# A change to a kernel

A Trainium2 kernel in raw Bass. Each change is traced through the code before it is run; then its result is given, and at the end why.

## The inputs

The reference program's inputs, by name, type and shape:

~~~text
x: float32 [2, 1024, 256]
ctx_1024: float32 [2, 77, 256]
L0_attn_ln_w: float32 [256]
L0_attn_ln_b: float32 [256]
L0_attn_in_proj_w: float32 [1160, 256]
L0_attn_conv_w: float32 [640, 1, 4]
L0_attn_conv_b: float32 [640]
L0_attn_dt_bias: float32 [8]
L0_attn_A_log: float32 [8]
L0_attn_D_skip: float32 [8]
L0_attn_norm_w: float32 [512]
L0_attn_out_proj_w: float32 [256, 512]
L0_ffn_gate_w: float32 [64, 256]
L0_ffn_gate_b: float32 [64]
L0_ffn_w1: float32 [64, 176, 256]
L0_ffn_w2: float32 [64, 256, 176]
L0_ffn_w3: float32 [64, 176, 256]
L0_ffn_ws1: float32 [352, 256]
L0_ffn_ws2: float32 [256, 352]
L0_ffn_ws3: float32 [352, 256]
~~~

## The kernel

This version passes the check below. Parts that the changes do not touch are left out, as marked.

~~~python
from contextlib import ExitStack
import numpy as np
import concourse.bass as bass
from concourse import mybir
F32 = mybir.dt.float32
I32 = mybir.dt.int32
U32 = mybir.dt.uint32
BF16 = mybir.dt.bfloat16
ALU = mybir.AluOpType
ACT = mybir.ActivationFunctionType
AX = mybir.AxisListType
P = 128
TOKENS, D = 2048, 256
SEQ = 1024
KD = D // P
TILES = 4
GROUP = TILES * P
GROUPS = TOKENS // GROUP
INNER, STATE, HEADS, HEAD = 512, 64, 8, 64
CONV_DIM, TAPS = INNER + 2 * STATE, 4
CB = CONV_DIM // P
PROJ = 2 * INNER + 2 * STATE + HEADS
CTX = 77
EXPERTS, TOP, CAP, FF = 64, 6, 128, 176
# ... lines 25 to 27 left out
RING, BUF = 8, 4
FIRST, DEEP = TOP, 6
# ... lines 30 to 32 left out
LAST = GROUPS - 1
# ... lines 34 to 39 left out
C_ID, C_LE, C_LT, C_ONE, C_IOTA, C_TOK, C_CARRY, C_PART, C_KEY = 0, 128, 256, 384, 512, 576, 592, 596, 600
C_ALL = C_KEY + EXPERTS
KEY = 2 * EXPERTS * CAP
def constants():
    c = np.zeros((P, C_ALL), np.float32)
    i = np.arange(P)
# ... lines 46 to 49 left out
    c[:, C_IOTA:C_IOTA + EXPERTS] = np.arange(EXPERTS)[None, :]
    c[:, C_TOK:C_TOK + TOKENS // P] = i[:, None] + P * np.arange(TOKENS // P)[None, :]
    c[:, C_CARRY:C_CARRY + GROUPS] = (np.arange(GROUPS) * GROUP % SEQ != 0)[None, :]
# ... lines 53 to 62 stand in the diff
    def of(self, g, k=None):
        return (g * self.per + (self.per if k is None else k)) * self.unit
# ... lines 65 to 76 stand in the diff
    TH = TILES * HEADS
    FILLS = 2 * TILES + 2 * TILES + 1
    LIST = FIRST + EXPERTS + RING
    FULL_GROUPS = 2
    SAFE = FULL_GROUPS * GROUP
    with ExitStack() as ctx:
        def sb(name, shape, dt=F32):
            return ctx.enter_context(nc.sbuf_tensor(name, shape, dt))
        def signal(name, per, unit=1, ahead=0):
            return Signal(nc, ctx, name, per, unit, ahead)
        bank = [ctx.enter_context(nc.psum_tensor(f"bank{i}", [P, 512], F32)) for i in range(8)]
        A, B, C, DD = bank[0:2], bank[2:4], bank[4:6], bank[6:8]
        cs = sb("cs", [P, C_ALL])
        ident, le, lt, ones = (cs[:, c:c + P] for c in (C_ID, C_LE, C_LT, C_ONE))
# ... lines 91 to 97 stand in the diff
        conv_b_s = sb("conv_b_s", [P, CB])
        rows8_s = sb("rows8_s", [P, 2, HEADS])
        neg_a = sb("neg_a", [P, HEADS])
        skip_w_s = sb("skip_w_s", [P, INNER // P])
        skip_diag = sb("skip_diag", [P, INNER // P, P])
        norm_w_s = sb("norm_w_s", [P, INNER // P])
        w_out_s = sb("w_out_s", [P, INNER // P, D])
        gate_s = sb("gate_s", [P, KD, EXPERTS])
# ... lines 106 to 124 left out
        dt_v, dt_abs, dt_u, dt_den, dt_s, dt_q, dt_p, dt_relu = (
            sb(f"dt_{n}", [P, TH]) for n in ("v", "abs", "u", "den", "s", "q", "p", "relu"))
        dt = sb("dt", [P, TILES, HEADS])
        a_s = sb("a_s", [P, TILES, HEADS])
# ... lines 129 to 131 left out
        cum = sb("cum", [P, TILES, HEADS])
        to_end = sb("to_end", [P, TILES, HEADS])
# ... lines 134 to 142 stand in the diff
        state = sb("state", [2 * STATE, TILES + 1, WIDE])
        y_off = sb("y_off", [P, TILES, INNER])
# ... lines 145 to 148 left out
        x1 = sb("x1", [P, TILES, D])
# ... lines 150 to 165 left out
        counts = sb("counts", [P, TILES + 1, EXPERTS], BF16)
# ... lines 167 to 172 left out
        e_num = sb("e_num", [EXPERTS, 6])
        e_hot = sb("e_hot", [EXPERTS, EXPERTS])
        f_hot = sb("f_hot", [EXPERTS, FIRST])
        e_blank = sb("e_blank", [1, RING])
        e_list_i = sb("e_list_i", [1, LIST + 1], I32)
# ... lines 178 to 195 left out
        yo = over(zs, 0, [P, RING, D])
        def up_weights(q, k, n):
            lo = k * W_UP + n * P
            return w_ring[q][:, lo:lo + (P if n < 2 else W_UP - 2 * P)]
# ... lines 200 to 206 stand in the diff
        s_second = signal("s_second", TILES, 16)
        s_zero = signal("s_zero", 4)
# ... lines 209 to 238 left out
        s_xs = signal("s_xs", TILES)
        s_btok = signal("s_btok", 1)
# ... lines 241 to 253 stand in the diff
        m_y = signal("m_y", TILES)
        m_off = signal("m_off", 2 * TILES)
# ... lines 256 to 287 left out
        s_elg = signal("s_elg", TILES)
# ... lines 289 to 295 left out
        m_rank = signal("m_rank", TILES)
        s_fits = signal("s_fits", 2 * TILES)
# ... lines 298 to 308 left out
        m_cnt = signal("m_cnt", 3)
        s_elist = signal("s_elist", 5)
# ... lines 311 to 330 left out
        def per_head(ap):
            return ap.rearrange("p (h c) -> p h c", h=HEADS)
        def half_heads(ap):
            return ap.rearrange("p (h c) -> p h c", h=HALF)
        def half_bank(banks, t):
            return banks[t // 2][:, t % 2 * D:(t % 2 + 1) * D]
        def score(t):
            return C[t // 2][:, t % 2 * P:t % 2 * P + CTX]
# ... lines 339 to 345 stand in the diff
            for g in range(LAST):
                scan(g)
                tail_and_front(g, g + 1)
            finale(LAST)
        def turned(g, t):
            return (DD if g == LAST and t < 2 else B)[t % 2]
# ... lines 352 to 355 left out
        def pair_end(t):
            return t // 2 * 2 + 2
# ... lines 358 to 364 left out
            def of(self, sig, back=0):
                n = self.j + 1 - back
                return n * sig.per * sig.unit if self.turn is None else (self.turn * RING + n) * (sig.per * sig.unit)
# ... lines 368 to 397 left out
        def _(sp):
# ... lines 399 to 404 left out
            load_x(0)
            sp.dma_start(cs[:], cst).then_inc(s_const.sem, 16)
# ... lines 407 to 413 stand in the diff
            sp.dma_start(ws3_s[:], ws3).then_inc(s_shared.sem, 16)
            for n, (lo, hi) in enumerate(SB):
                sp.dma_start(ws2_s[0:hi - lo, n, :], ws2[lo:hi, :]).then_inc(s_shared.sem, 16)
            def fill_rows(lo, hi):
                sp.dma_start(rows_dram[lo * CAP:hi * CAP].rearrange("(n p) w -> p n w", p=P),
                             blank[:].unsqueeze(1).to_broadcast([P, hi - lo, ROW])).then_inc(s_table.sem, 16)
            def fill_sum(lo, hi):
                sp.dma_start(acc[lo * P:hi * P].rearrange("(n p) d -> p n d", p=P),
                             blank[:, 0:D].unsqueeze(1).to_broadcast([P, hi - lo, D])).then_inc(s_second.sem, 16)
            def move_c(g):
                sp.wait_ge(s_conv.sem, s_conv.of(g))
                if g:
                    sp.wait_ge(m_g.sem, m_g.of(g - 1))
# ... lines 427 to 432 stand in the diff
            def scan(g):
# ... lines 434 to 437 left out
                sp.dma_start(ctx_s[:], ctx_in[g]).then_inc(ctx_loaded.sem, 16)
                sp.dma_start(ctx_t_s[:], ctx_t[g]).then_inc(ctx_loaded.sem, 16)
                if g:
# ... lines 441 to 454 stand in the diff
                if g == 0:
# ... lines 456 to 462 left out
                if g == 1:
# ... lines 464 to 470 stand in the diff
            def entry(at):
# ... lines 472 to 479 left out
            sp.wait_ge(m_y.sem, m_y.of(LAST))
            for q in range(FIRST):
                load_expert(q, full[q])
            sp.wait_ge(t_yg.sem, t_yg.of(LAST))
            sp.wait_ge(s_sumsq.sem, s_sumsq.of(LAST))
# ... lines 485 to 488 left out
            sp.wait_ge(s_elist.sem, s_elist.of(0))
# ... lines 490 to 531 left out
        def _(pool):
# ... lines 533 to 623 left out
            def add_early(step):
                rows, index, b = yo[:, step.slot(), :], tab_s[:, step.slot(), :], step.odd()
# ... lines 626 to 673 left out
            def add_rows(step):
                rows, index, b = yo[:, step.slot(-1), :], tab_s[:, step.slot(-1), :], step.odd(-1)
# ... lines 676 to 697 left out
        def _(act):
            act.wait_ge(s_early.sem, s_early.of(0))
            act.activation(neg_a[:], rows8_s[:, 1, :], ACT.Exp).then_inc(s_exp_a.sem, 1)
            def channels(g):
                for t in range(TILES):
# ... lines 703 to 705 left out
                    for k in range(KD):
                        ins = act.activation(xnt[:, k, t * P:(t + 1) * P], DD[t % 2][:, k * P:(k + 1) * P],
# ... lines 708 to 730 left out
            def token_major(g):
                for t in range(TILES):
# ... lines 733 to 735 left out
                    act.activation(xs[:, t, :], DD[t % 2][:], ACT.Copy).then_inc(s_xs.sem, 1)
# ... lines 737 to 739 left out
                act.activation(b_tok[:].rearrange("p t n -> p (t n)"), C[0][:, 0:TILES * STATE], ACT.Copy).then_inc(s_btok.sem, 1)
# ... lines 741 to 751 left out
            def scan(g):
# ... lines 753 to 756 left out
                for half in range(2):
                    side = slice(half * STATE, (half + 1) * STATE)
# ... lines 759 to 769 stand in the diff
                        act.wait_ge(s_drop.sem, s_drop.of(g, 2 * t + half + 1))
                        pair = m_s[:, t, half * (HEADS // 2):(half + 1) * (HEADS // 2), :]
                        act.activation(pair, pair, ACT.Exp, scale=-1.0).then_inc(s_decay.sem, 1)
# ... lines 773 to 784 left out
            def rows_to_score(g, tiles=ALL):
                for t in tiles:
# ... lines 787 to 789 left out
                    act.activation(xl_t[:, t % 2].rearrange("p k c -> p (k c)"), turned(g, t)[:, 0:D], ACT.Copy).then_inc(s_xlt.sem, 1)
# ... lines 791 to 900 left out
        def _(dve):
# ... lines 902 to 961 left out
            def dt_after(g):
                dve.wait_ge(s_u.sem, s_u.of(g))
                dve.tensor_scalar(dt_den[:], dt_u[:], 2.0, None, ALU.add).then_inc(s_sq.sem, 1)
                dve.wait_ge(s_sq.sem, s_sq.of(g, 1))
                dve.reciprocal(dt_den[:], dt_den[:]).then_inc(s_sq.sem, 1)
                dve.wait_ge(s_sq.sem, s_sq.of(g, 2))
                dve.tensor_tensor(dt_s[:], dt_u[:], dt_den[:], ALU.mult).then_inc(s_sq.sem, 1)
                dve.wait_ge(s_sq.sem, s_sq.of(g, 3))
                dve.tensor_tensor(dt_q[:], dt_s[:], dt_s[:], ALU.mult).then_inc(s_sq.sem, 1)
                dve.wait_ge(s_sq.sem, s_sq.of(g))
                dve.tensor_scalar(dt_p[:], dt_q[:], ATANH[0], None, ALU.mult).then_inc(s_poly.sem, 1)
                for n, c in enumerate(ATANH[1:]):
                    dve.wait_ge(s_poly.sem, s_poly.of(g, n + 1))
                    dve.scalar_tensor_tensor(out=dt_p[:], in0=dt_p[:], scalar=c, in1=dt_q[:],
                                             op0=ALU.add, op1=ALU.mult).then_inc(s_poly.sem, 1)
                dve.wait_ge(s_poly.sem, s_poly.of(g, len(ATANH)))
                dve.scalar_tensor_tensor(out=dt_p[:], in0=dt_p[:], scalar=1.0, in1=dt_s[:],
                                         op0=ALU.add, op1=ALU.mult).then_inc(s_poly.sem, 1)
                dve.wait_ge(s_poly.sem, s_poly.of(g))
                dve.wait_ge(s_dtv.sem, s_dtv.of(g))
                dve.scalar_tensor_tensor(out=dt[:].rearrange(flat), in0=dt_p[:], scalar=2.0,
                                         in1=dt_relu[:], op0=ALU.mult, op1=ALU.add).then_inc(s_dt.sem, 1)
                dve.wait_ge(s_dt.sem, s_dt.of(g, 1))
                if g == 0:
                    dve.wait_ge(s_wout.sem, s_wout.of(0))
                dve.tensor_tensor(a_s[:], dt[:], neg_a[:].unsqueeze(1).to_broadcast([P, TILES, HEADS]),
                                  ALU.mult).then_inc(s_dt.sem, 1)
# ... lines 989 to 995 left out
            def front(g):
# ... lines 997 to 1001 left out
                dve.wait_ge(s_weights.sem, s_weights.of(0))
# ... lines 1003 to 1007 left out
                for c in range(INNER // P):
                    dve.tensor_scalar(skip_diag[:, c, :], ident, skip_w_s[:, c:c + 1], None, ALU.mult).then_inc(s_diag.sem, 1)
                dve.tensor_copy(lt_b[:], lt).then_inc(s_small.sem, 1)
                dve.tensor_copy(ones_b[:], ones).then_inc(s_small.sem, 1)
# ... lines 1012 to 1014 left out
                first_apply(1)
# ... lines 1016 to 1043 stand in the diff
                if g * GROUP % SEQ == 0:
                    dve.memset(state[:, 0, :], 0.0).then_inc(s_state.sem, 1)
# ... lines 1046 to 1048 left out
                dve.tensor_tensor(gm[:], C[0][:].rearrange("p (t l) -> p t l", t=TILES),
                                  le.unsqueeze(1).to_broadcast([P, TILES, P]), ALU.mult).then_inc(s_gm.sem, 1)
                dve.wait_ge(s_gm.sem, s_gm.of(g))
                inputs(g)
            def masked_decay(g, t):
                dve.wait_ge(s_decay.sem, s_decay.of(g, 2 * t + 2))
                dve.tensor_tensor(m_s[:, t], m_s[:, t],
                                  gm[:, t, :].unsqueeze(1).to_broadcast([P, HEADS, P]), ALU.mult).then_inc(s_m.sem, 1)
            def next_state(g, t):
                dve.wait_ge(m_state.sem, m_state.of(g, 2 * t + 2))
                dve.wait_ge(s_sdec.sem, s_sdec.of(g, t + 1))
                dve.tensor_tensor(state[:, t + 1, :], C[1][:, 0:WIDE], state[:, t + 1, :], ALU.add).then_inc(s_state.sem, 1)
# ... lines 1061 to 1140 left out
            def choose(g, tiles=ALL):
# ... lines 1142 to 1164 left out
                if tiles[0] == 0:
                    if g:
                        dve.wait_ge(s_counts.sem, s_counts.of(g - 1))
                    dve.tensor_copy(counts[:, 0, :], counts[:, TILES, :]).then_inc(s_counts.sem, 1)
                for t in tiles:
                    dve.wait_ge(s_chosen.sem, s_chosen.of(g, t + 1))
                    dve.wait_ge(s_counts.sem, s_counts.of(g, t + 1))
                    dve.tensor_tensor(counts[:, t + 1, :], counts[:, t, :], chosen[:, t, :], ALU.add).then_inc(s_counts.sem, 1)
            def shared_mult(g, n):
                lo, hi = SB[n]
                dve.wait_ge(m_s3.sem, m_s3.of(g, n + 1))
                dve.wait_ge(s_hs.sem, s_hs.of(g, n + 1))
                dve.tensor_tensor(hs[0:hi - lo, n, :], shared_banks(g, n)[1][0:hi - lo, :], hs[0:hi - lo, n, :],
# ... lines 1178 to 1185 stand in the diff
                                             in1=cs[:, C_KEY:C_KEY + EXPERTS], op0=ALU.mult, op1=ALU.add).then_inc(s_fits.sem, 1)
                for t in tiles:
                    dve.wait_ge(s_fits.sem, s_fits.of(g, 2 * t + 2))
# ... lines 1189 to 1192 left out
                for t in tiles:
                    dve.wait_ge(s_order.sem, s_order.of(g, t + 1))
                    dve.tensor_scalar(slot_i[:, g % 2, t, :], top_key[:, t, :], -1.0, float(KEY), ALU.mult, ALU.add).then_inc(s_slot.sem, 1)
            def layer_out(g, tiles):
                for t in tiles:
# ... lines 1198 to 1201 left out
                    dve.tensor_tensor(o_s[:, t, :], half_bank(C, t % 2), x2[:, t, :], ALU.add).then_inc(s_o.sem, 1)
            active, e_rank = e_num[:, 1:2], e_num[:, 2:3]
            is_full, f_rank, is_early = e_num[:, 3:4], e_num[:, 4:5], e_num[:, 5:6]
            def full_flags():
                dve.wait_ge(m_full.sem, m_full.of(0, 1))
                dve.tensor_scalar(is_full, C[1][0:EXPERTS, 0:1], float(CAP), None, ALU.is_ge).then_inc(s_full.sem, 1)
            def full_order():
                dve.wait_ge(m_full.sem, m_full.of(0, 2))
                dve.tensor_copy(f_rank, C[1][0:EXPERTS, 1:2]).then_inc(s_full.sem, 1)
                dve.wait_ge(s_full.sem, s_full.of(0, 2))
                dve.tensor_scalar(is_early, f_rank, float(FIRST), is_full, ALU.is_lt, ALU.mult).then_inc(s_full.sem, 1)
                dve.tensor_scalar(f_hot[:], cs[0:EXPERTS, C_IOTA:C_IOTA + FIRST], f_rank, is_full,
                                  ALU.is_equal, ALU.mult).then_inc(s_full.sem, 1)
            def full_list():
                dve.wait_ge(m_full.sem, m_full.of(0, 3))
                dve.tensor_scalar(e_list_i[:, 0:FIRST], C[1][0:1, 0:FIRST], float(EXPERTS), None, ALU.add).then_inc(s_full.sem, 1)
# ... lines 1218 to 1235 stand in the diff
                conv_taps(f, 0)
                conv_taps(f, 1)
# ... lines 1238 to 1248 left out
                if g + 2 < GROUPS:
                    first_apply(g + 2)
                conv_taps(f, 3)
# ... lines 1252 to 1263 stand in the diff
                dve.wait_ge(xb_in[q].sem, step.round(xb_in[q]))
                dve.tensor_copy(weight[:, q:q + 1], xb[q][:, bass.ds(e + D, 1)]).then_inc(s_wt.sem, 1)
# ... lines 1266 to 1355 left out
            dve.wait_ge(s_elist.sem, s_elist.of(0))
# ... lines 1357 to 1359 left out
        def _(pe):
            def blocks(src, dst, n):
                for k in range(n):
                    ins = pe.transpose(dst[:, k * P:(k + 1) * P], src[:, k * P:(k + 1) * P], ident)
                return ins
            def turn_in(g):
                if g == 0:
                    pe.wait_ge(s_const.sem, s_const.of(0))
# ... lines 1368 to 1374 stand in the diff
            def project_z(g, tiles=range(TILES)):
                if g == 0:
                    pe.wait_ge(s_weights.sem, s_weights.of(0))
                for t in tiles:
# ... lines 1379 to 1384 left out
                    for k in range(KD):
                        ins = pe.matmul(DD[t % 2][:], xnt[:, k, t * P:(t + 1) * P], w_in_s[:, k, 0:INNER],
                                        start=(k == 0), stop=(k == KD - 1))
                    ins.then_inc(m_z.sem, 1)
            def project_x(g, c):
# ... lines 1390 to 1395 left out
                for k in range(KD):
                    ins = pe.matmul(DD[c % 2][:], w_in_s[:, k, INNER + c * P:INNER + (c + 1) * P],
                                    xnt[:, k, :], start=(k == 0), stop=(k == KD - 1))
                ins.then_inc(m_x.sem, 1)
            def project_dt(g):
                pe.wait_ge(s_raw.sem, s_raw.of(g, CB - 1))
                for t in range(TILES):
                    for k in range(KD):
                        ins = pe.matmul(DD[1][:, t * HEADS:(t + 1) * HEADS], xnt[:, k, t * P:(t + 1) * P],
                                        w_in_s[:, k, PROJ - HEADS:], start=(k == 0), stop=(k == KD - 1))
                ins.then_inc(m_dt.sem, 1)
            def token_major(g):
                pe.wait_ge(s_z.sem, s_z.of(g))
                for t in range(TILES):
                    if t == 0:
                        pe.wait_ge(s_conv.sem, s_conv.of(g, CB - 1))
                    if t >= 2:
                        pe.wait_ge(s_xs.sem, s_xs.of(g, t - 1))
                    for c in range(INNER // P):
                        ins = pe.transpose(DD[t % 2][:, c * P:(c + 1) * P], conv[:, c, t * P:(t + 1) * P], ident)
                    ins.then_inc(t_x.sem, 1)
                pe.wait_ge(s_conv.sem, s_conv.of(g))
                if g:
                    pe.wait_ge(s_fits.sem, s_fits.of(g - 1))
                for t in range(TILES):
                    ins = pe.transpose(C[0][:, t * STATE:(t + 1) * STATE], conv[0:STATE, CB - 1, t * P:(t + 1) * P],
                                       ident[0:STATE, 0:STATE])
                ins.then_inc(t_b.sem, 1)
            def front(g):
                turn_in(g)
                for c in range(CB):
# ... lines 1427 to 1459 stand in the diff
                    pe.wait_ge(s_hs.sem, s_hs.of(g - 1))
                if t:
                    pe.wait_ge(s_yoff.sem, s_yoff.of(g, 2 * t))
                for half, c_rows in enumerate((c_t[:, t * P:(t + 1) * P], conv[STATE:P, CB - 1, t * P:(t + 1) * P])):
                    pe.matmul(half_bank(A[half:half + 1], t % 2), c_rows, state[half * STATE:(half + 1) * STATE, t, :],
                              start=True, stop=True).then_inc(m_off.sem, 1)
            def new_state(g, t):
# ... lines 1467 to 1471 left out
                for half in range(2):
                    pe.matmul(C[1][half * STATE:(half + 1) * STATE, 0:WIDE], b_tok[:, t, :],
                              xdec[:, t, half * WIDE:(half + 1) * WIDE], start=True, stop=True).then_inc(m_state.sem, 1)
# ... lines 1475 to 1484 left out
            def heads_out(g, t):
                pe.wait_ge(s_m.sem, s_m.of(g, t + 1))
                pe.wait_ge(s_xdt.sem, s_xdt.of(g, t + 1))
                for h in range(HEADS):
                    ins = pe.matmul(B[t % 2][:, h * HEAD:(h + 1) * HEAD], m_s[:, t, h, :],
# ... lines 1490 to 1504 stand in the diff
                    if t == TILES - 2:
                        turn_in(g + 1)
# ... lines 1507 to 1513 stand in the diff
            def project_out(g, t):
# ... lines 1515 to 1519 left out
                for k in range(INNER // P):
                    ins = pe.matmul(half_bank(A, t), yg_t[:, t % 2, k, :], w_out_s[:, k, :],
                                    start=(k == 0), stop=(k == INNER // P - 1))
                ins.then_inc(m_out.sem, 1)
# ... lines 1524 to 1534 left out
            def attention_score(g, t):
# ... lines 1536 to 1546 left out
                for k in range(KD):
                    ins = pe.matmul(score(t), xl_t[:, t % 2, k, :], ctx_t_s[:, k, :],
# ... lines 1549 to 1574 left out
            def logits(g, tiles=ALL):
                for t in tiles:
                    pe.wait_ge(s_xft.sem, s_xft.of(g, t + 1))
                    for k in range(KD):
                        ins = pe.matmul(logit(t), xf_t[:, k, t * P:(t + 1) * P], gate_s[:, k, :],
                                        start=(k == 0), stop=(k == KD - 1))
                    ins.then_inc(m_lg.sem, 1)
            def shared_in(g, n):
# ... lines 1583 to 1590 left out
                for k in range(KD):
                    ins = pe.matmul(into[0][0:hi - lo, :], ws1_s[:, k, lo:hi], xf_t[:, k, :],
                                    start=(k == 0), stop=(k == KD - 1))
                ins.then_inc(m_s1.sem, 1)
                if n >= back:
                    pe.wait_ge(s_hm.sem, s_hm.of(g, n + 1 - back))
                for k in range(KD):
                    ins = pe.matmul(into[1][0:hi - lo, :], ws3_s[:, k, lo:hi], xf_t[:, k, :],
                                    start=(k == 0), stop=(k == KD - 1))
                ins.then_inc(m_s3.sem, 1)
            def ranks(g, tiles=ALL):
                if g == 0:
                    pe.wait_ge(s_small.sem, s_small.of(0))
                for t in tiles:
                    pe.wait_ge(s_chosen.sem, s_chosen.of(g, t + 1))
# ... lines 1606 to 1611 stand in the diff
            def shared_out(g, tiles):
                if g:
                    pe.wait_ge(s_hm.sem, s_hm.of(g))
                if g:
                    pe.wait_ge(s_fits.sem, s_fits.of(g))
                pe.wait_ge(s_gm.sem, s_gm.of(min(g + 1, GROUPS - 1)))
                if tiles[0]:
                    pe.wait_ge(s_o.sem, s_o.of(g, tiles[0]))
                for t in tiles:
                    for n, (lo, hi) in enumerate(SB):
                        ins = pe.matmul(half_bank(C, t % 2), hs[0:hi - lo, n, t * P:(t + 1) * P],
                                        ws2_s[0:hi - lo, n, :], start=(n == 0), stop=(n == len(SB) - 1))
                    ins.then_inc(m_sh.sem, 1)
            def tail_and_front(g, f):
# ... lines 1626 to 1634 left out
                turn_xf(g)
# ... lines 1636 to 1645 stand in the diff
                if step.needs(back - ahead):
                    pe.wait_ge(s_xbt.sem, step.of(s_xbt, back - ahead))
                to = turned_rows(step, ahead)
                for k in range(KD):
                    ins = pe.transpose(to[:, k * P:(k + 1) * P], xb[q][:, k * P:(k + 1) * P], ident)
                ins.then_inc(t_xb.sem, 1)
            def up(step):
# ... lines 1653 to 1657 left out
                for n in range(3):
                    for k in range(KD):
                        w = up_weights(q, k, n)
                        ins = pe.matmul(B[b][0:w.shape[1], n * P:(n + 1) * P], w, xb_t[:, step.buf(), k, :],
                                        start=(k == 0), stop=(k == KD - 1))
                ins.then_inc(m_h.sem, 1)
# ... lines 1664 to 1679 left out
            def count_full():
                pe.matmul(C[1][0:EXPERTS, 0:1], counts[:, 0, :], ones_b[:, 0:1], start=True, stop=True).then_inc(m_full.sem, 1)
            def order_full():
                pe.wait_ge(s_full.sem, s_full.of(0, 1))
                pe.matmul(C[1][0:EXPERTS, 1:2], lt[0:EXPERTS, 0:EXPERTS], e_num[:, 3:4], start=True, stop=True).then_inc(m_full.sem, 1)
            def list_full():
                pe.wait_ge(s_full.sem, s_full.of(0, 4))
# ... lines 1687 to 1713 stand in the diff
                inter(g, 3)
# ... lines 1715 to 1766 left out
                pe.wait_ge(s_elist.sem, s_elist.of(0))
# ... lines 1768 to 1775 left out
            pe.wait_ge(s_o.sem, s_o.of(LAST))
            pe.wait_ge(s_elist.sem, s_elist.of(0))
            n_active = number_of(pe, slice(LIST, LIST + 1), FIRST + EXPERTS, FIRST)
            steps(pe, n_active, step_matmuls)
# ... lines 1780 to 1786 stand in the diff
        return np.ascontiguousarray(np.asarray(a))
    def on_partitions(a):
        a = np.asarray(a)
        return lay(np.swapaxes(a.reshape((a.shape[0] // P, P) + a.shape[1:]), 0, 1))
    ctx_rows = np.asarray(ctx_1024)
    of_group = np.arange(GROUPS) * GROUP // SEQ
    w1, w3, w2 = (np.asarray(w).transpose(0, 2, 1) for w in (L0_ffn_w1, L0_ffn_w3, L0_ffn_w2))
    gap = np.zeros((EXPERTS, D, P // 2 - TAIL), w1.dtype)
    w_up = np.concatenate([w1[:, :, 0:P], w3[:, :, 0:P], w1[:, :, P:], gap, w3[:, :, P:]], axis=2)
    w_up = w_up.reshape(EXPERTS, KD, P, W_UP).transpose(0, 2, 1, 3).reshape(EXPERTS, P, KD * W_UP)
    def and_blank(a):
        return lay(np.concatenate([a, np.zeros_like(a[0:1])]))
# ... lines 1799 to 1805 stand in the diff
        "conv_b": on_partitions(L0_attn_conv_b),
        "rows8": lay(np.broadcast_to(np.stack([np.asarray(L0_attn_dt_bias), np.asarray(L0_attn_A_log)])[None],
                                     (P, 2, HEADS))),
        "skip_w": on_partitions(np.repeat(np.asarray(L0_attn_D_skip), HEAD)),
        "norm_w": on_partitions(L0_attn_norm_w),
        "w_out": on_partitions(np.asarray(L0_attn_out_proj_w).T),
        "ctx_in": lay(ctx_rows[of_group]),
# ... lines 1813 to 1828 left out
~~~

## The check

Each version is built for the chip and then run in the instruction-level simulator with its race detector on. The run must end, and the outputs must be finite and agree with the reference within bounds. A version can fail by a data race, a semaphore race, a deadlock, NaN or inf, wrong values, a read of memory that it has not written, or a refusal by the build. The simulator fills memory that was never written with NaN and refuses most reads of bytes that still belong to an earlier tile. The race detector takes semaphore waits and drains, with what follows from them, as order. Queue order serves between TensorE's matmuls and transposes, except in the row-tile case below; on another engine it does not order a compute instruction's write after an earlier compute instruction's read, whatever the distance. It also counts as data races, when nothing orders them, two engines on one PSUM bank and 32-partition quadrant, reads included; two matmuls from different row tiles of one tiling mode into one bank and quadrant; and two Pool instructions in which different Q7 cores both read or both write the same 16 partitions, the cores being counted from each operand's start partition. A wait on an engine's compute instruction covers its earlier compute instructions. Most reads of SBUF or PSUM bytes last written under another tensor's name are refused, padding included.

## Change 1, to the kernel above

~~~diff
--- before.py
+++ after.py
@@ -53,10 +53,6 @@
     c[:, C_PART] = i - EXPERTS
     c[:, C_KEY:C_KEY + EXPERTS] = KEY - CAP * np.arange(EXPERTS)[None, :]
     return c
-def row_pickers():
-    r = np.arange(3 * TILES * HEADS) % (TILES * HEADS)
-    pick = r[:, None] == np.arange(TILES * HEADS)[None, :]
-    return np.ascontiguousarray(np.broadcast_to(pick[:, :, None], (len(r), TILES * HEADS, P)))
 class Signal:
     def __init__(self, nc, ctx, name, per, unit=1, ahead=0):
         self.sem, self.per, self.unit, self.ahead = ctx.enter_context(nc.semaphore(name)), per, unit, ahead
@@ -65,12 +61,13 @@
     def turn(self, i, k=None):
         k = self.per if k is None else k
         return i * (self.per * self.unit) + (k + self.ahead) * self.unit
-def decoder_layer(nc, x, cst, picks, lnwb, w_in, conv_w, conv_b, rows8, skip_w, norm_w, w_out, ctx_in, ctx_t,
+def decoder_layer(nc, x, cst, lnwb, w_in, conv_w, conv_b, rows8, skip_w, norm_w, w_out, ctx_in, ctx_t,
                   gate_t, gate_b, w_main, w_tail, ws1, ws3, ws2, out):
     ROW = D + EXPERTS + 1
     TOK = ROW - 1
     rows_dram = nc.dram_tensor("expert_rows", ((EXPERTS + 1) * CAP, ROW), F32, kind="Internal").ap()
     acc = nc.dram_tensor("second_sum", (TOKENS, D), F32, kind="Internal").ap()
+    sums_dram = nc.dram_tensor("decay_sums", (GROUPS, TILES, HEADS, P), F32, kind="Internal").ap()
     rows_v = rows_dram.rearrange("(e c) w -> e c w", c=CAP)
     x_v = x.rearrange("(g t p) d -> g p t d", p=P, t=TILES)
     out_v = out.rearrange("(g t p) d -> g p t d", p=P, t=TILES)
@@ -91,7 +88,6 @@
         iota = cs[:, C_IOTA:C_IOTA + EXPERTS]
         lt_b = sb("lt_b", [P, P], BF16)
         ones_b = sb("ones_b", [P, P], BF16)
-        pick_s = sb("pick_s", [3 * TH, TH, P], BF16)
         lnwb_s = sb("lnwb_s", [P, 2, KD])
         w_in_s = sb("w_in_s", [P, KD, PROJ])
         conv_w_s = sb("conv_w_s", [P, CB, TAPS])
@@ -134,9 +130,7 @@
         e_cum = sb("e_cum", [P, TILES, HEADS])
         e_end = sb("e_end", [P, TILES, HEADS])
         e_tot = sb("e_tot", [P, TILES, HALF])
-        cum_parts = sb("cum_parts", [3 * TH, P], BF16)
-        cum_mid = sb("cum_mid", [TH, P], BF16)
-        cum_rest = sb("cum_rest", [TH, 2, P])
+        cum_row = sb("cum_row", [TH, P])
         xdec = sb("xdec", [P, TILES, INNER])
         gm = sb("gm", [P, TILES, P])
         m_s = sb("m_s", [P, TILES, HEADS, P])
@@ -200,7 +194,7 @@
         s_const = signal("s_const", 1, 16)
         s_early = signal("s_early", 4, 16)
         s_w_in = signal("s_w_in", 1, 16)
-        s_weights = signal("s_weights", 6, 16)
+        s_weights = signal("s_weights", 5, 16)
         s_shared = signal("s_shared", 5, 16)
         s_blank = signal("s_blank", 2)
         s_table = signal("s_table", FILLS, 16)
@@ -241,13 +235,14 @@
         s_xdt = signal("s_xdt", TILES)
         m_cum = signal("m_cum", 3)
         s_cum = signal("s_cum", 2)
-        s_parts = signal("s_parts", 6)
+        s_row = signal("s_row", 1)
+        row_out = signal("row_out", 1, 16)
+        rows_in_m = [signal(f"rows_in_m{t}", 1, 16) for t in range(TILES)]
         s_ecum = signal("s_ecum", 4)
         s_diag = signal("s_diag", INNER // P)
         s_xdec = signal("s_xdec", TILES)
         m_g = signal("m_g", 1)
         s_gm = signal("s_gm", 1)
-        m_rows = signal("m_rows", 2 * TILES)
         s_drop = signal("s_drop", 2 * TILES)
         s_decay = signal("s_decay", 2 * TILES)
         s_m = signal("s_m", TILES)
@@ -339,7 +334,7 @@
         def logit(t):
             return C[t // 2][:, t % 2 * EXPERTS:(t % 2 + 1) * EXPERTS]
         def rank(t):
-            return C[t // 2][:, D + t % 2 * EXPERTS:D + (t % 2 + 1) * EXPERTS]
+            return C[0][:, D + t * EXPERTS:D + (t + 1) * EXPERTS]
         ALL, PAIRS = range(TILES), (range(0, 2), range(2, 4))
         def rounds(front, scan, tail_and_front, finale):
             front(0)
@@ -407,7 +402,7 @@
             for dst, src in ((lnwb_s, lnwb), (rows8_s, rows8), (conv_w_s, conv_w), (conv_b_s, conv_b)):
                 sp.dma_start(dst[:], src).then_inc(s_early.sem, 16)
             sp.dma_start(w_in_s[:], w_in).then_inc(s_w_in.sem, 16)
-            for dst, src in ((pick_s, picks), (skip_w_s, skip_w), (norm_w_s, norm_w), (w_out_s, w_out), (gate_s, gate_t),
+            for dst, src in ((skip_w_s, skip_w), (norm_w_s, norm_w), (w_out_s, w_out), (gate_s, gate_t),
                              (gate_b_s, gate_b)):
                 sp.dma_start(dst[:], src).then_inc(s_weights.sem, 16)
             sp.dma_start(ws1_s[:], ws1).then_inc(s_shared.sem, 16)
@@ -427,6 +422,15 @@
                 if g:
                     sp.wait_ge(m_off.sem, m_off.of(g - 1))
                 sp.dma_start(c_t[:], conv[STATE:P, CB - 1, :]).then_inc(c_moved.sem, 16)
+            def spread_rows(g, tiles):
+                if tiles[0] == 0:
+                    sp.wait_ge(s_row.sem, s_row.of(g))
+                    sp.dma_start(sums_dram[g].rearrange("t h l -> (t h) l"), cum_row[:]).then_inc(row_out.sem, 16)
+                    if g:
+                        sp.wait_ge(m_y.sem, m_y.of(g - 1))
+                    sp.wait_ge(row_out.sem, row_out.of(g))
+                for t in tiles:
+                    sp.dma_start(m_s[:, t], sums_dram[g, t].unsqueeze(0).to_broadcast([P, HEADS, P])).then_inc(rows_in_m[t].sem, 16)
             def store_out(g):
                 sp.wait_ge(s_o.sem, s_o.of(g))
                 sp.dma_start(out_v[g], o_s[:]).then_inc(o_out.sem, 16)
@@ -441,14 +445,16 @@
                     store_out(g - 1)
                 if g == 0:
                     for t in range(TILES):
-                        sp.wait_ge(m_rows.sem, m_rows.of(g, 2 * t + 2))
+                        sp.wait_ge(s_decay.sem, s_decay.of(g, 2 * t + 2))
                         fill_rows(8 * t, 8 * t + 4)
                         sp.wait_ge(m_y.sem, m_y.of(g, t + 1))
                         fill_rows(8 * t + 4, 8 * t + 8)
             def front(g):
                 load_x(1)
                 sp.wait_ge(s_blank.sem, s_blank.of(0))
+                spread_rows(g, range(0, 1))
                 move_c(g)
+                spread_rows(g, range(1, TILES))
             def tail_and_front(g, f):
                 if g + 2 < GROUPS:
                     load_x(g + 2)
@@ -464,7 +470,9 @@
                     for t in range(TILES):
                         sp.wait_ge(m_att.sem, m_att.of(g, t + 1))
                         fill_sum(4 * t, 4 * t + 4)
+                spread_rows(f, range(0, 1))
                 move_c(f)
+                spread_rows(f, range(1, TILES))
             def finale(g):
                 scan(g)
             rounds(front, scan, tail_and_front, finale)
@@ -759,11 +767,11 @@
                     total = C[1][side, TH:2 * TH].rearrange("p (t h) -> p t h", h=HEADS)
                     act.activation(e_tot[side], total[:, :, half * HALF:(half + 1) * HALF], ACT.Exp).then_inc(s_ecum.sem, 1)
                 for t in range(TILES):
+                    act.wait_ge(rows_in_m[t].sem, rows_in_m[t].of(g))
                     for half in range(2):
-                        act.wait_ge(m_rows.sem, m_rows.of(g, 2 * t + half + 1))
                         for j in range(HEADS // 2):
                             h = half * (HEADS // 2) + j
-                            ins = act.activation(m_s[:, t, h, :], DD[half][:, j * P:(j + 1) * P], ACT.Relu,
+                            ins = act.activation(m_s[:, t, h, :], m_s[:, t, h, :], ACT.Relu,
                                                  scale=-1.0, bias=cum[:, t, h:h + 1])
                         ins.then_inc(s_drop.sem, 1)
                     for half in range(2):
@@ -1016,28 +1024,20 @@
                 dt_before(g)
                 conv_taps(g, 2)
                 conv_taps(g, 3)
+                dt_after(g)
                 conv_taps(g, 4)
-                dt_after(g)
                 scan_in(g)
             def scan_in(g):
                 dve.wait_ge(m_cum.sem, m_cum.of(g))
                 if g:
-                    dve.wait_ge(m_rows.sem, m_rows.of(g - 1))
-                rows = C[1][0:TH, 2 * TH:2 * TH + P]
-                dve.tensor_copy(cum_parts[0:TH, :], rows).then_inc(s_parts.sem, 1)
+                    dve.wait_ge(row_out.sem, row_out.of(g - 1))
+                dve.tensor_copy(cum_row[:], C[1][0:TH, 2 * TH:2 * TH + P]).then_inc(s_row.sem, 1)
+                if g:
+                    dve.wait_ge(s_drop.sem, s_drop.of(g - 1))
                 dve.tensor_copy(cum[:].rearrange(flat), C[1][:, 0:TH]).then_inc(s_cum.sem, 1)
-                dve.wait_ge(s_parts.sem, s_parts.of(g, 1))
-                dve.tensor_tensor(cum_rest[:, 0, :], rows, cum_parts[0:TH, :], ALU.subtract).then_inc(s_parts.sem, 1)
                 dve.wait_ge(s_cum.sem, s_cum.of(g, 1))
                 dve.tensor_tensor(to_end[:].rearrange(flat), C[1][:, TH:2 * TH], cum[:].rearrange(flat),
                                   ALU.subtract).then_inc(s_cum.sem, 1)
-                dve.wait_ge(s_parts.sem, s_parts.of(g, 2))
-                dve.tensor_copy(cum_mid[:], cum_rest[:, 0, :]).then_inc(s_parts.sem, 1)
-                dve.wait_ge(s_parts.sem, s_parts.of(g, 3))
-                dve.tensor_tensor(cum_rest[:, 1, :], cum_rest[:, 0, :], cum_mid[:], ALU.subtract).then_inc(s_parts.sem, 1)
-                dve.tensor_copy(cum_parts[TH:2 * TH, :], cum_mid[:]).then_inc(s_parts.sem, 1)
-                dve.wait_ge(s_parts.sem, s_parts.of(g, 4))
-                dve.tensor_copy(cum_parts[2 * TH:3 * TH, :], cum_rest[:, 1, :]).then_inc(s_parts.sem, 1)
             def scan_start(g):
                 if g:
                     dve.wait_ge(s_state.sem, s_state.of(g - 1))
@@ -1178,8 +1178,8 @@
                                   ALU.mult).then_inc(s_hm.sem, 1)
             def place(g, tiles=ALL):
                 for t in tiles:
-                    if t % 2 == 0:
-                        dve.wait_ge(m_rank.sem, m_rank.of(g, pair_end(t)))
+                    if t == tiles[0]:
+                        dve.wait_ge(m_rank.sem, m_rank.of(g, tiles[-1] + 1))
                     dve.scalar_tensor_tensor(out=fits[:, t, :], in0=rank(t), scalar=float(CAP),
                                              in1=chosen[:, t, :], op0=ALU.is_lt, op1=ALU.mult).then_inc(s_fits.sem, 1)
                     dve.scalar_tensor_tensor(out=key[:, t, :], in0=rank(t), scalar=-1.0,
@@ -1218,18 +1218,18 @@
             def first_counts():
                 dve.wait_ge(m_cnt.sem, m_cnt.of(0, 1))
                 dve.wait_ge(s_full.sem, s_full.of(0, 3))
-                dve.tensor_scalar(active, C[0][0:EXPERTS, 0:1], 1.0, is_early, ALU.min, ALU.subtract).then_inc(s_elist.sem, 1)
+                dve.tensor_scalar(active, C[1][0:EXPERTS, 0:1], 1.0, is_early, ALU.min, ALU.subtract).then_inc(s_elist.sem, 1)
             def active_order():
                 dve.wait_ge(m_cnt.sem, m_cnt.of(0, 2))
-                dve.tensor_copy(e_rank, C[0][0:EXPERTS, 1:2]).then_inc(s_elist.sem, 1)
+                dve.tensor_copy(e_rank, C[1][0:EXPERTS, 1:2]).then_inc(s_elist.sem, 1)
                 dve.wait_ge(s_elist.sem, s_elist.of(0, 2))
                 dve.tensor_scalar(e_hot[:], cs[0:EXPERTS, C_IOTA:C_IOTA + EXPERTS], e_rank, active,
                                   ALU.is_equal, ALU.mult).then_inc(s_elist.sem, 1)
             def active_list():
                 dve.wait_ge(m_cnt.sem, m_cnt.of(0, 3))
-                dve.tensor_scalar(e_list_i[:, FIRST:FIRST + EXPERTS], C[0][0:1, P:P + EXPERTS], float(EXPERTS), None,
+                dve.tensor_scalar(e_list_i[:, FIRST:FIRST + EXPERTS], C[1][0:1, P:P + EXPERTS], float(EXPERTS), None,
                                   ALU.add).then_inc(s_elist.sem, 1)
-                dve.tensor_scalar(e_list_i[:, LIST:], C[0][0:1, 2:3], float(FIRST), None,
+                dve.tensor_scalar(e_list_i[:, LIST:], C[1][0:1, 2:3], float(FIRST), None,
                                   ALU.add).then_inc(s_elist.sem, 1)
             def tail_and_front(g, f):
                 halo(f)
@@ -1252,12 +1252,12 @@
                 choose_max(g)
                 dt_after(f)
                 choose(g)
+                scan_in(f)
                 shared_mult(g, 0)
                 conv_taps(f, 4)
                 shared_mult(g, 1)
                 place(g)
                 shared_mult(g, 2)
-                scan_in(f)
             def keep_weight(step, at):
                 e = number_of(dve, at, EXPERTS)
                 q = step.slot()
@@ -1368,7 +1368,7 @@
                 for t in range(TILES):
                     pe.wait_ge(s_xh.sem, s_xh.of(g, t + 1))
                     if g and t == 0:
-                        pe.wait_ge(s_drop.sem, s_drop.of(g - 1))
+                        pe.wait_ge(s_xs.sem, s_xs.of(g - 1))
                     if t >= 2:
                         pe.wait_ge(s_xnt.sem, s_xnt.of(g, t - 1))
                     blocks(xh[:, t, :], DD[t % 2], KD).then_inc(t_xh.sem, 1)
@@ -1427,33 +1427,24 @@
                     project_x(g, c)
                 project_dt(g)
                 project_z(g)
+                decay_sums(g)
                 token_major(g)
-                scan_in(g)
-            def scan_in(g):
+                b_times_c(g)
+            def decay_sums(g):
                 pe.wait_ge(s_dt.sem, s_dt.of(g))
+                if g:
+                    pe.wait_ge(s_elg.sem, s_elg.of(g - 1))
                 a_all = a_s[:].rearrange(flat)
                 pe.matmul(C[1][:, 0:TH], le, a_all, start=True, stop=True).then_inc(m_cum.sem, 1)
                 pe.matmul(C[1][:, TH:2 * TH], ones, a_all, start=True, stop=True).then_inc(m_cum.sem, 1)
                 pe.matmul(C[1][0:TH, 2 * TH:2 * TH + P], a_all, le, start=True, stop=True).then_inc(m_cum.sem, 1)
+            def b_times_c(g):
                 pe.wait_ge(c_moved.sem, c_moved.of(g))
                 pe.wait_ge(s_btok.sem, s_btok.of(g))
                 for t in range(TILES):
                     ins = pe.matmul(C[0][:, t * P:(t + 1) * P], conv[0:STATE, CB - 1, t * P:(t + 1) * P],
                                     c_t[:, t * P:(t + 1) * P], start=True, stop=True)
                 ins.then_inc(m_g.sem, 1)
-            def rows(g, t):
-                if t == 0:
-                    pe.wait_ge(s_parts.sem, s_parts.of(g))
-                for half in range(2):
-                    if t:
-                        pe.wait_ge(s_drop.sem, s_drop.of(g, 2 * t - 1 + half))
-                    elif half == 0:
-                        pe.wait_ge(s_xs.sem, s_xs.of(g))
-                    for j in range(HEADS // 2):
-                        h = t * HEADS + half * (HEADS // 2) + j
-                        ins = pe.matmul(DD[half][:, j * P:(j + 1) * P], pick_s[:, h, :], cum_parts[:],
-                                        start=True, stop=True)
-                    ins.then_inc(m_rows.sem, 1)
             def inter(g, t):
                 pe.wait_ge(s_state.sem, s_state.of(g, t + 1))
                 if g and t == 0:
@@ -1490,15 +1481,10 @@
                                     xdt[:, t, h * HEAD:(h + 1) * HEAD], start=False, stop=(h == HEADS - 1))
                 ins.then_inc(m_y.sem, 1)
             def scan(g):
-                rows(g, 0)
                 for t in range(TILES):
                     inter(g, t)
-                    if t == 0:
-                        rows(g, 1)
                     new_state(g, t)
                     skip(g, t)
-                    if t + 2 < TILES:
-                        rows(g, t + 2)
                     if t % 2 and g:
                         shared_out(g - 1, (t - 1, t))
                     heads_out(g, t)
@@ -1507,7 +1493,7 @@
             def turn_yg(g, t):
                 pe.wait_ge(s_yg.sem, s_yg.of(g, t + 1))
                 if g == LAST:
-                    pe.wait_ge(s_drop.sem, s_drop.of(g))
+                    pe.wait_ge(s_xs.sem, s_xs.of(g))
                 elif t < 2:
                     pe.wait_ge(s_ysum.sem, s_ysum.of(g, min(t + 3, TILES)))
                 blocks(yg[:, t, :], turned(g, t), INNER // P).then_inc(t_yg.sem, 1)
@@ -1606,6 +1592,8 @@
                     pe.wait_ge(s_counts.sem, s_counts.of(g, t + 1))
                     if t % 2 == 0:
                         pe.wait_ge(s_elg.sem, s_elg.of(g, pair_end(t)))
+                    if g == LAST and t == 2:
+                        pe.wait_ge(s_fits.sem, s_fits.of(g, 2 * t))
                     pe.matmul(rank(t), lt_b[:], chosen[:, t, :], start=True, stop=False)
                     pe.matmul(rank(t), ones_b[:], counts[:, t, :],
                               start=False, stop=True).then_inc(m_rank.sem, 1)
@@ -1636,10 +1624,11 @@
                 logits(g)
                 shared_in(g, 0)
                 shared_in(g, 1)
+                decay_sums(f)
                 ranks(g)
                 shared_in(g, 2)
                 token_major(f)
-                scan_in(f)
+                b_times_c(f)
             def rows_in(step, ahead):
                 q, back = step.slot(ahead), 1 if step.early(ahead) else 2
                 pe.wait_ge(xb_in[q].sem, step.round(xb_in[q], ahead))
@@ -1687,27 +1676,22 @@
                 pe.matmul(C[1][0:1, 0:FIRST], cs[0:EXPERTS, C_PART:C_PART + 1], f_hot[:], start=True, stop=True).then_inc(m_full.sem, 1)
             def count_all(g):
                 pe.wait_ge(s_counts.sem, s_counts.of(g))
-                pe.wait_ge(s_fits.sem, s_fits.of(g, TILES))
-                pe.matmul(C[0][0:EXPERTS, 0:1], counts[:, TILES, :], ones_b[:, 0:1], start=True, stop=True).then_inc(m_cnt.sem, 1)
+                pe.wait_ge(s_elg.sem, s_elg.of(g))
+                pe.matmul(C[1][0:EXPERTS, 0:1], counts[:, TILES, :], ones_b[:, 0:1], start=True, stop=True).then_inc(m_cnt.sem, 1)
             def order_active():
                 pe.wait_ge(s_elist.sem, s_elist.of(0, 1))
-                pe.matmul(C[0][0:EXPERTS, 1:2], lt[0:EXPERTS, 0:EXPERTS], e_num[:, 1:2], start=True, stop=True).then_inc(m_cnt.sem, 1)
+                pe.matmul(C[1][0:EXPERTS, 1:2], lt[0:EXPERTS, 0:EXPERTS], e_num[:, 1:2], start=True, stop=True).then_inc(m_cnt.sem, 1)
             def list_active():
                 pe.wait_ge(s_elist.sem, s_elist.of(0, 3))
-                pe.matmul(C[0][0:1, P:P + EXPERTS], cs[0:EXPERTS, C_PART:C_PART + 1], e_hot[:], start=True, stop=True)
-                pe.matmul(C[0][0:1, 2:3], ones[0:EXPERTS, 0:1], e_num[:, 1:2], start=True, stop=True).then_inc(m_cnt.sem, 1)
+                pe.matmul(C[1][0:1, P:P + EXPERTS], cs[0:EXPERTS, C_PART:C_PART + 1], e_hot[:], start=True, stop=True)
+                pe.matmul(C[1][0:1, 2:3], ones[0:EXPERTS, 0:1], e_num[:, 1:2], start=True, stop=True).then_inc(m_cnt.sem, 1)
             def finale(g):
                 early, late = PAIRS
                 step = [Step(None, j) for j in range(FIRST)]
-                rows(g, 0)
                 for t in (0, 1, 2):
                     inter(g, t)
-                    if t == 0:
-                        rows(g, 1)
                     new_state(g, t)
                     skip(g, t)
-                    if t + 2 < TILES:
-                        rows(g, t + 2)
                     if t == 1:
                         shared_out(g - 1, early)
                     heads_out(g, t)
@@ -1780,7 +1764,6 @@
 def kernel(x, ctx_1024, L0_attn_ln_w, L0_attn_ln_b, L0_attn_in_proj_w, L0_attn_conv_w, L0_attn_conv_b,
            L0_attn_dt_bias, L0_attn_A_log, L0_attn_D_skip, L0_attn_norm_w, L0_attn_out_proj_w, L0_ffn_gate_w,
            L0_ffn_gate_b, L0_ffn_w1, L0_ffn_w2, L0_ffn_w3, L0_ffn_ws1, L0_ffn_ws2, L0_ffn_ws3):
-    import ml_dtypes
     import concourse.bacc as _bacc
     from concourse.bass_utils import run_bass_kernel_spmd as _run
     def lay(a):
@@ -1799,7 +1782,6 @@
     arrays = {
         "x": lay(np.asarray(x).reshape(TOKENS, D)),
         "cst": constants(),
-        "picks": row_pickers().astype(ml_dtypes.bfloat16),
         "lnwb": lay(np.stack([on_partitions(L0_attn_ln_w), on_partitions(L0_attn_ln_b)], axis=1)),
         "w_in": on_partitions(np.asarray(L0_attn_in_proj_w).T),
         "conv_w": on_partitions(np.asarray(L0_attn_conv_w)[:, 0, :]),
~~~

### Trace

1. The hunks in order:
- `row_pickers` is removed, along with the `picks` input, `pick_s` and the `ml_dtypes` import.
- `sums_dram` [4,4,8,128] is added.
- `cum_parts`, `cum_mid` and `cum_rest` become `cum_row` [32,128] F32.
- `s_weights` goes from 6 to 5. `s_parts` and `m_rows` become `s_row`, `row_out` and `rows_in_m0..3`.
- `rank(t)` moves wholly into C[0], columns 256..511.
- SP gains `spread_rows`, placed around `move_c`. The fill pacing uses `s_decay`.
- ACT does Relu in place on `m_s` instead of reading DD.
- DVE has a shorter `scan_in`, with `dt_after` before tap 4 in front and `scan_in(f)` before `shared_mult(g, 0)`. `place` waits once.
- The active-expert counts move from C[0] to C[1].
- PE drops `rows` and splits `scan_in` into `decay_sums` and `b_times_c`. The DD waits become `s_xs`, and `ranks` gains an `s_fits` wait.

2. Load counts and shapes. The weights tuple now holds skip_w, norm_w, w_out, gate and gate_b, so 5 DMAs match `signal("s_weights", 5, 16)`. `C[1][0:TH, 2*TH:2*TH+P]` is rows 0..31, columns 64..191, which is 32x128 and matches `cum_row[:]`. The DRAM side `(t h) l` is 32x128, and the return broadcast is [128,8,128], the shape of `m_s[:, t]`. The last dimension is contiguous on both sides. `pick_s` took 32*128*2 = 8192 bytes and `cum_row` takes 512, so SBUF shrinks.

3. Values. The third matmul gives a_all.T @ le, so row t*8+h holds the cumulative sum over l. ACT then forms Relu(-row[l] + cum[p,t,h]), the same expression that DD used to supply. The three-part bf16 split is gone and the row stays fp32. DMA neither casts nor touches PSUM here, since DVE evacuates first. An in-place ACTIVATE over identical addresses changes no element before its own read.

4. Does the DRAM round trip have order? The store waits `s_row.of(g)`. The loads follow `sp.wait_ge(row_out.sem, row_out.of(g))`, with values 16, 32, 48, 64. The Trainium skill's DMA page says queue placement does not order two DMAs and the full completion count does, which is what is waited for. Each g has its own DRAM slice. `cum_row` is rewritten only after `row_out.of(g - 1)`.

5. Could a count be met by the wrong increment? `row_out` for g follows `s_row.of(g)`, which DVE issues after its `row_out.of(g-1)` wait. `rows_in_m[t]` has one DMA per group. The next is issued after `m_y.of(g)`, which depends on the ACT work behind the previous wait. At most one transfer is in flight per semaphore.

6. Is `m_s` free when SP writes it? For g=1, SP waits `m_y.of(0)` = 4, the last heads_out. That follows `s_m`, itself after `s_decay`, so ACT, DVE and PE accesses are covered. Tiles 1..3 come later in the same SP program. After the load, ACT waits `rows_in_m[t].of(g)`. At the end, `load_expert` on SP already follows `m_y.of(LAST)`. Whether another name overlays `m_s` in the tail stands in lines left out.

7. `cum` has readers on ACT as the bias. The new `s_drop.of(g - 1)` wait precedes the overwrite and also covers ACT's earlier work, such as its `to_end` reads. For the new group, `rows_in_m[0]` proves only the `cum_row` copy, which precedes the `cum` copy, so the old order through `s_parts` is gone. ACT's own wait at 753-756 is left out. The exponentials ahead of the Relu include the one of `to_end`, whose input exists only at `s_cum.of(g)`, after `cum`.

8. Deadlock in the tail? DVE runs dt_after(f), choose(g), scan_in(f), shared_mult(g,0). PE runs logits, shared_in 0, shared_in 1, decay_sums(f), ranks. `scan_in(f)` needs `decay_sums(f)`, so shared_in(g,1) must not need shared_mult(g,0). The wait is `if n >= back: ... s_hm.of(g, n+1-back)`. With back = 1 this would be a cycle; `back` is in left-out lines. `inter` waits on `s_hs` before it reuses both A banks, which fits into[0] alternating over A[0] and A[1], so back = 2. Then shared_in(g,2) needs only hm 1, after `decay_sums`. No printed line gives a cycle.

9. The other waits in `decay_sums(f)`: `s_dt.of(f)` comes from dt_after(f), before choose(g). The old ranks already needed choose(g), so its inputs cannot depend on later PE work. `s_elg.of(g)` was needed by ranks t=2 as well. On SP, s_row(f) comes before tap 4 and `move_c(f)` follows, so nothing PE needs is held in a circle. In front, DVE reaches scan_in after tap 4; PE's decay_sums needs only s_dt.

10. C[1] during the overlap. logits t=2,3 are read before `s_elg.of(g)`, and only then does decay_sums write. Ranks now sit in C[0], so nothing printed overwrites the sums before `new_state`. DVE reads C[1] after `m_cum` reaches its full 3.

11. C[0] for ranks. t=0 waits elg 2, covering logits 0 and 1. In a normal group `place` waits for all four ranks before its first read. In the last group, pair 2,3 waits `s_fits.of(g, 4)`, which is 2 increments for each of tiles 0 and 1, and `place(early)` waits `m_rank` 2. The start flag clears bits, not data, and each rank pair is issued back to back. Token_major's C[0] write waits `s_fits.of(g-1)`, and shared_out waits `s_fits.of(g)`.

12. Waits removed with `rows`. DD: turn_in and the last turn_yg now wait `s_xs`, the last ACT read of DD, since the Relu no longer reads it. B banks: `s_parts` also covered shared_mult. `inter(g,0)` waits `s_state.of(g,1)`, produced in scan_start after all three shared_mults and the C[1] copies, so the DVE side is still covered.

13. ACT's C[1] reads, `e_tot` included, were previously covered before new_state(g,0) by rows(g,1)'s `s_drop` waits. Now the waits in `new_state` at 1467-1471, or those behind `xdec`, must reach `s_ecum` 4. Those lines are left out. A wait at 2 only would leave the two `e_tot` reads against a PE write in one bank. Nothing printed shows such a short wait, so this stays open.

14. Active counts in C[1]. count_all waits `s_counts` and `s_elg.of(g)`, after every logit read. order_active waits elist 1 and list_active waits elist 3, each after the DVE read of the previous column. The readers were all moved with the writers: columns 0, 1, 2 and 128..191. The final shared_out uses C[0], a different bank. The full-list reads precede through `s_full`, and `first_counts` also waits `s_full` 3.

15. Weighing. The new DMA path, the bank moves and the semaphore totals close on printed lines. The riskiest new access is the broadcast into `m_s`, closed by `m_y.of(g - 1)` and `row_out.of(g)`. What remains is the lost `s_drop` cover for ACT's C[1] reads (a possible race) and the value of `back` (a possible cycle). Neither is shown to fail. The forecast is a pass.

Verdict before the run: it passes the check (chance of passing: 77 in 100).

### Result

The version passed the check.

## Why change 1 passed

A near version failed with a semaphore race:

~~~text
SemaphoreRace: Activation (I-1979) waits for semaphore $146 rows_in_m >= 16, which can be met by SP (I-76) (incremented it to 16) and also by SP (I-81) (incremented it to 64): on hardware the wait may pass after either.
~~~

From that version to this one (the hunks that bear on the fault; 3 others are left out):

~~~diff
--- before.py
+++ after.py
@@ -238,5 +238,5 @@
         s_row = signal("s_row", 1)
         row_out = signal("row_out", 1, 16)
-        rows_in_m = signal("rows_in_m", TILES, 16)
+        rows_in_m = [signal(f"rows_in_m{t}", 1, 16) for t in range(TILES)]
         s_ecum = signal("s_ecum", 4)
         s_diag = signal("s_diag", INNER // P)
@@ -431,5 +431,5 @@
                     sp.wait_ge(row_out.sem, row_out.of(g))
                 for t in tiles:
-                    sp.dma_start(m_s[:, t], sums_dram[g, t].unsqueeze(0).to_broadcast([P, HEADS, P])).then_inc(rows_in_m.sem, 16)
+                    sp.dma_start(m_s[:, t], sums_dram[g, t].unsqueeze(0).to_broadcast([P, HEADS, P])).then_inc(rows_in_m[t].sem, 16)
             def store_out(g):
                 sp.wait_ge(s_o.sem, s_o.of(g))
@@ -768,5 +768,5 @@
                     act.activation(e_tot[side], total[:, :, half * HALF:(half + 1) * HALF], ACT.Exp).then_inc(s_ecum.sem, 1)
                 for t in range(TILES):
-                    act.wait_ge(rows_in_m.sem, rows_in_m.of(g, t + 1))
+                    act.wait_ge(rows_in_m[t].sem, rows_in_m[t].of(g))
                     for half in range(2):
                         for j in range(HEADS // 2):
~~~

The easiest place to break was the handover of the broadcast rows from SP's DMAs to ACT. `spread_rows` issues four loads into `m_s` for a group, and nothing makes one wait for another. In the near version all four added 16 to one `rows_in_m`, and ACT waited for `rows_in_m.of(g, t + 1)`, so for tile 0 of group 0 it waited for 16. The message says that wait "can be met by SP (I-76)" and "also by SP (I-81)", which the simulated order took to 64. I-81 is likely the fourth load.

The rule is in the message and in the Trainium skill's DMA page: DMAs in flight together finish their parts independently, so a shared count short of their total does not tell which has landed, and each in-flight slot that is waited for separately needs its own semaphore.

Here `rows_in_m = [signal(f"rows_in_m{t}", 1, 16) for t in range(TILES)]` gives each tile its own, with `act.wait_ge(rows_in_m[t].sem, rows_in_m[t].of(g))`. For g = 0 only one increment exists that can reach 16. The next load on that semaphore is issued after `sp.wait_ge(m_y.sem, m_y.of(g - 1))`, behind ACT's earlier wait. `row_out` also has one transfer in flight, held by `s_row` and DVE's `row_out.of(g - 1)` wait.

Three other hunks of the near diff are not printed; the message names only `rows_in_m`.

On a chip. No chip run of this version is shown, and a pass in the simulator leaves that open.

The trace in hindsight. Step 5 decided it: "At most one transfer is in flight per semaphore", which is exactly what the near version lacked; step 4 closed the DRAM order.

Step 8 rested on inference for `back`, step 13 on the unprinted waits of `new_state`, step 7 partly on unprinted ACT waits, and step 6 left an overlay of `m_s` open. The pass settles for the checker that no cycle, no `e_tot` conflict on `C[1]`, no race on `cum` and no clash over `m_s` arises; it does not reveal those lines or the value of `back`.

To carry over. When several DMAs that may be in flight together feed a consumer piece by piece, check that each piece has its own semaphore, and that the next DMA's increment on it is ordered after the consumer's earlier wait or after the increments which that wait counted.
